# Normalised residual convolutions around a per-channel matrix inverse series

A Trainium2 kernel in raw Bass, and a series of changes to it. Each change is traced through the code, then its result is given.

The kernel runs eight batches through a software pipeline: `cycles` issues cycles 0 and 1, a `Fori` loop, and cycles `B - 2` and `B - 1` on each engine's own queue. The convolutions work on windows of 8 rows by 16 channels, in six groups of blocks; each group takes nine matmuls over high and low parts into `conv_ps[g % 2]`, which Activation drains with `conv_out`. Between them, each channel's 128 by 128 Gram matrix goes into `R_ps`, the powers of its scaled form less `ident` are copied out by `act_step`, and `pe_apply` multiplies the last power and sums of powers onto `V` and `VT` through `V_ps`, in two rounds of two chunks. The vector engine computes statistics, residuals and sums, Pool adds the powers and fills padding columns, and the DMA queues move windows and rows. Cumulative semaphores order the engines: `at(per, b, n)` is the count that batch `b` has reached after its own `n` increments.

## The inputs

The reference program's inputs, by name, type and shape:

~~~text
x: float32 [8, 16, 128, 128]
L0_conv_weights: float32 [16, 16, 3, 3]
L0_conv_biases: float32 [16]
L2_conv_weight: float32 [16, 16, 3, 3]
L3_conv_K: float32 [3, 3, 16, 16]
~~~

## The kernel

This version passes the check below. Parts that the changes do not touch are left out, as marked.

~~~python
import concourse.bass as bass
import numpy as np
from concourse import mybir
from contextlib import ExitStack
B, C, H, W = 8, 16, 128, 128
G = 8
GC = C // G
EPS = 1e-5
TAPS = 3
WIN = 8
OUT_ROWS = WIN - TAPS + 1
NBLK = -(-H // OUT_ROWS)
LAST_ROW = H + 1 - WIN
OP = OUT_ROWS * C
FULL = (NBLK - 1) * OUT_ROWS
SPLIT_G = [(0, 4), (4, 4), (8, 4), (12, 4), (16, 4), (20, 2)]
NG = len(SPLIT_G)
WN = TAPS * OP
NMAT = 4
ROUNDS = C // (2 * NMAT)
NCHK = C // NMAT
POWERS = 4
APPLIED = 4
K_IDENT = 0
K_SEL = K_IDENT + 128
K_RES = K_SEL + 128
K_TAP = K_RES + WN
K_HOT = K_TAP + TAPS * OUT_ROWS
K_EDGE = K_HOT + G
K_SHARE = K_EDGE + 4
K_ALL = K_SHARE + 4
def window_row(k):
    return OUT_ROWS * k - 1 if k < NBLK - 1 else LAST_ROW
# ... lines 34 to 62 left out
def at(per, b, n=0):
    return b * per + n
def wait(eng, sem, value):
    if isinstance(value, int) and value <= 0:
        return
    eng.wait_ge(sem, value)
def build(nc, x, w0, b0, w2, w3, consts, y, rows_dram):
    f32, f32r = mybir.dt.float32, mybir.dt.float32r
    ALU, ACT, AX = mybir.AluOpType, mybir.ActivationFunctionType, mybir.AxisListType
    ctx = ExitStack()
    with ctx:
        def sb(name, shape, dt=f32):
            return ctx.enter_context(nc.sbuf_tensor(name, shape, dt))
        def pb(name, shape):
            return ctx.enter_context(nc.psum_tensor(name, shape, f32))
        def sem(name):
            return ctx.enter_context(nc.semaphore(name))
# ... lines 80 to 97 left out
        class Conv:
            def __init__(self, name, weights, d=None):
                self.name = name
                self.weights = weights
# ... lines 102 to 124 left out
            def __init__(self, name, own, host):
                self.name, self.base = name, own.base
                self.win, self.d, self.out, self.w, self.scaled = host.win, host.d, host.out, host.w, host.scaled
                self.col = sb(f"col_{name}", [128, 16])
                self.mv = sb(f"mv_{name}", [128, 2, 2])
                self.bn = sb(f"bn_{name}", [128, NBLK // 3 + 1, 6])
                self.s_stat, self.s_sum, self.s_ve, self.s_sd = own.s_stat, own.s_sum, own.s_ve, own.s_sd
                self.s_fix, self.s_w, self.s_dh, self.s_dl = own.s_fix, own.s_w, own.s_dh, own.s_dl
                self.s_acc, self.s_out, self.s_chain = own.s_acc, own.s_out, own.s_chain
# ... lines 134 to 140 left out
        DN = sb("DN", [H, C, W])
# ... lines 142 to 144 left out
        x1_dram = nc.dram_tensor("x1_dram", (H, C, W), f32, kind="Internal").ap()
# ... lines 146 to 151 left out
        V = [sb(f"V{ch}", [128, NMAT, 128]) for ch in range(NCHK)]
        U = [sb(f"U{ch}", [128, NMAT, 128]) for ch in range(NCHK)]
# ... lines 154 to 201 left out
        SP_X, POOL_X = (0, 1, 2, 5), (3, 4)
        SP_Y, POOL_Y = (0, 2, 4, 5), (1, 3)
        def windows_of(groups):
            return sum(SPLIT_G[g][1] for g in groups)
# ... lines 206 to 211 left out
        def load_x(eng, b, g):
# ... lines 213 to 217 left out
            else:
                wait(eng, cA.s_dl, at(NG, b - 1, g + 1))
            k0, kn = SPLIT_G[g]
            for k in range(k0, k0 + kn):
# ... lines 222 to 226 left out
        def store_x1(sp, b):
            wait(sp, s_x1, at(16 * n_x1, b))
            second = isinstance(b, int) and b == 1
            out = (cA1 if second else cA).out
            for g, (k0, kn) in enumerate(SPLIT_G):
                sp.wait_ge(cA.s_out, at(NG, b, g + 1))
                regular = min(kn, NBLK - 1 - k0)
                rows = x1_dram[OUT_ROWS * k0:OUT_ROWS * (k0 + regular), :, :]
                sp.dma_start(rows.rearrange("(k r) c w -> (r c) k w", r=OUT_ROWS),
                             out[:, k0:k0 + regular, :]).then_inc(s_x1d, 16)
                if regular < kn:
                    first_row = FULL - (LAST_ROW + 1)
                    sp.dma_start(x1_dram[FULL:H, :, :].rearrange("h c w -> (h c) w"),
                                 out[first_row * C:OP, NBLK - 1, :]).then_inc(s_x1d, 16)
        def load_x1(sp, b):
            wait(sp, s_keep, at(1, b))
            wait(sp, s_U, at(NCHK, b - 1, 2))
            sp.wait_ge(s_x1d, at(16 * n_x1d, b, 16 * n_x1d))
            for c0 in (0, C // 2):
                sp.dma_start(x1[:, c0:c0 + C // 2, :], x1_dram[:, c0:c0 + C // 2, :]).then_inc(s_x1, 16)
        def store_x2(sp, b, ch):
            if ch == 0:
                wait(sp, cC.s_dl, at(NG, b))
            sp.wait_ge(s_x2, at(NCHK, b, ch + 1))
            cs = slice(NMAT * ch, NMAT * (ch + 1))
            sp.dma_start(rows_dram[1:H + 1, cs, :], x2[:, cs, :]).then_inc(s_xs, 16)
        def store_x2_edges(sp, b):
            sp.wait_ge(s_x2, at(NCHK, b, NCHK))
            sp.dma_start(rows_dram[0:1, :, :], x2[H - 1:H, :, :]).then_inc(s_xs, 16)
            sp.dma_start(rows_dram[H + 1:H + 2, :, :], x2[0:1, :, :]).then_inc(s_xs, 16)
        def load_x2(sp, b, g):
            if g == 0:
                wait(sp, cC.s_dl, at(NG, b))
                if isinstance(b, int) and b == 0:
                    sp.wait_ge(cA.s_dl, 2 * NG)
                sp.wait_ge(s_xs, at(16 * n_xs, b, 16 * n_xs))
            k0, kn = SPLIT_G[g]
            regular = min(kn, NBLK - 1 - k0)
            def windows(first_row, n):
                return bass.AP(tensor=rows_dram.tensor, offset=rows_dram.offset + first_row * C * W,
                               ap=[[W, WIN * C], [OUT_ROWS * C * W, n], [1, W]])
            sp.dma_start(cC.win[:, k0:k0 + regular, :], windows(OUT_ROWS * k0, regular))\
                .then_inc(s_first_C[g] if g < 2 else cC.s_win, 16)
            if regular < kn:
                sp.dma_start(cC.win[:, NBLK - 1:NBLK, :], windows(LAST_ROW + 1, 1)).then_inc(cC.s_win, 16)
        def windows_from_windows(sp, b):
            sp.wait_ge(cC.s_out, at(NG, b, NG))
            wait(sp, cD.s_dl, at(NG, b))
            o, w, last = cC.out, cD.win, NBLK - 1
            above = window_row(last) - OUT_ROWS * (last - 1)
            below = OUT_ROWS * last - (LAST_ROW + 1)
            sp.dma_start(w[C:C + OP, :, :], o[:, :, :]).then_inc(cD.s_win, 16)
            sp.dma_start(w[0:C, 1:last, :], o[OP - C:OP, 0:last - 1, :]).then_inc(cD.s_win, 16)
            sp.dma_start(w[0:C, last, :], o[above * C:(above + 1) * C, last - 1, :]).then_inc(cD.s_win, 16)
            sp.dma_start(w[(WIN - 1) * C:, 0:last - 1, :], o[0:C, 1:last, :]).then_inc(cD.s_win, 16)
            sp.dma_start(w[(WIN - 1) * C:, last - 1, :], o[below * C:(below + 1) * C, last, :])\
                .then_inc(cD.s_win, 16)
        TAIL = [(k0, k1, min(k1 // SPLIT_G[0][1] + 1, NG)) for k0, k1 in ((0, 9), (9, 18), (18, NBLK))]
        n_tail = [3, 3, 5]
        def windows_from_windows_last(sp):
            o, w, last = cC.out, cD.win, NBLK - 1
            wait(sp, cD.s_dl, at(NG, B - 1))
            for (k0, k1, groups), s in zip(TAIL, s_tail):
                sp.wait_ge(cC.s_out, at(NG, B - 1, groups))
                sp.dma_start(w[C:C + OP, k0:k1, :], o[:, k0:k1, :]).then_inc(s, 16)
                a0, a1 = max(k0, 1), min(k1, last)
# ... lines 293 to 298 left out
            sp.dma_start(w[(WIN - 1) * C:, last - 1, :], o[below * C:(below + 1) * C, last, :])\
                .then_inc(s_tail[-1], 16)
        def store_y(sp, b, groups=range(NG), done=None):
            done = done or s_y
            def rows(lo, hi):
                return y[bass.ds(b, 1), :, lo:hi, :].rearrange("b c h w -> (b h) c w")
            wait(sp, s_ycol, at(1, b, 1))
            if 0 in groups:
                sp.dma_start(rows(H - 1, H), cC.out[OP - C:OP, NBLK - 1, :]).then_inc(s_yrow, 16)
            for g in groups:
                k0, kn = SPLIT_G[g]
                wait(sp, cD.s_out, at(NG, b, g + 1))
                for k in reversed(range(k0, k0 + kn)):
                    if k < NBLK - 1:
# ... lines 313 to 316 left out
        def half_rsqrt(dve, link, inv, ve, sd, t):
            link(dve.reciprocal(t, sd))
            link(dve.scalar_tensor_tensor(t, ve, t, sd, ALU.mult, ALU.add))
            link(dve.reciprocal(inv, t))
        class Chain:
            def __init__(self, eng, s, per, b, done=0):
                self.eng, self.s, self.per, self.b, self.n = eng, s, per, b, done
            def __call__(self, ins):
                self.n += 1
                ins.then_inc(self.s, 1)
                self.eng.wait_ge(self.s, at(self.per, self.b, self.n))
        MEAN, NEG, VE, SD, T1, T2, INV, OUTB, DEV, ADD, SPARE, PART, SUM = 0, 1, 2, 3, 4, 5, 6, 7, 8, 10, 12, 13, 14
        def col(c, j, n=1, rows=128):
            return c.col[0:rows, j:j + n]
        NWIN_1, NWIN_2, NWIN_3 = 3, 8, 3
        NWIN = NWIN_1 + NWIN_2 + NWIN_3 + 2
        def is_tail(c, b):
            return c is cD and isinstance(b, int) and b == B - 1
        def shares(dve, link, c, b, main, last):
            rows, j = (OP, 2) if is_tail(c, b) else (128, 0)
            link(dve.tensor_tensor(col(c, PART, rows=rows), last, share[0:rows, j + 1:j + 2], ALU.mult))
            dve.scalar_tensor_tensor(col(c, SUM, rows=rows), main, share[0:rows, j:j + 1],
                                     col(c, PART, rows=rows), ALU.mult, ALU.add).then_inc(c.s_stat, 1)
        def win_stats_1(dve, c, b, *parts):
            n, last = (n_x3 if c is cD else n_x), NBLK // 3
            tail = is_tail(c, b)
            rows, src = (OP, cC.out) if tail else (128, c.win)
            for part in parts:
                turn = b if c is cD or (isinstance(b, int) and b == 0) else b - 1
                if c is cA1 and part < 2:
                    dve.wait_ge(*((s_xsp1, 16 * n_xs_sp), (s_xpool1, 16 * n))[part])
                elif c is cA and part == 0:
                    dve.wait_ge(s_xsp, at(16 * n_xs_sp, turn, 16 * n_xs_sp))
                elif not tail and c is not cA1 and part == (1 if c is cA else 0):
                    dve.wait_ge(c.s_win, at(16 * n, turn, 16 * n))
                for j in (range(3), range(3, 6), range(6, last), ())[part]:
                    if tail:
                        dve.wait_ge(cC.s_out, at(NG, b, (3 * j + 2) // SPLIT_G[0][1] + 1))
                    dve.bn_stats(c.bn[0:rows, j, :], src[:, 3 * j:3 * j + 3, :])
                if part == 2:
                    link = Chain(dve, c.s_chain, NWIN, b)
                    link(dve.bn_stats(c.bn[0:rows, last, :], src[:, NBLK - 1, :]))
                    dve.memset(col(c, SPARE), 0.0)
                    dve.bn_aggr(c.mv[0:rows, 0, :], c.bn[0:rows, 0:last, :])
                    link(dve.bn_aggr(c.mv[0:rows, 1, :], c.bn[0:rows, last, :]))
                if part == 3:
                    link = Chain(dve, c.s_chain, NWIN, b, NWIN_1 - 1)
                    shares(dve, link, c, b, c.mv[0:rows, 0, 0:1], c.mv[0:rows, 1, 0:1])
                    assert link.n == NWIN_1
# ... lines 366 to 393 left out
        def last_window(dve, c):
            return dve.tensor_scalar(c.win[:, NBLK - 1, :], c.win[:, NBLK - 1, :], edge_keep[:, 1:2],
                                     col(c, ADD + 1), ALU.mult, ALU.add)
        def win_stats_3(dve, c, b):
            link = Chain(dve, c.s_chain, NWIN, b, NWIN_1 + NWIN_2)
            dve.wait_ge(c.s_sum, at(2, b, 2))
            dve.tensor_scalar(col(c, VE), win_ps[:, 1:2], EPS, None, ALU.add).then_inc(c.s_ve, 1)
            dve.wait_ge(c.s_sd, at(1, b, 1))
            half_rsqrt(dve, link, col(c, INV), col(c, VE), col(c, SD), col(c, T1))
        def win_weights(dve, c, b):
            conv_weights(dve, Chain(dve, c.s_chain, NWIN, b, NWIN - 2), c, b, col(c, INV))
        def conv_weights(dve, link, c, b, inv):
            if c is not cA1:
                wait(dve, c.s_acc, at(NG, b))
            if c is cC and isinstance(b, int) and b == 0:
                dve.wait_ge(cA.s_acc, 2 * NG)
            link(dve.scalar_tensor_tensor(c.scaled[:, :], c.base[:, :], inv, residual, ALU.mult, ALU.add))
            link(dve.tensor_copy(c.w[:, 0, :], c.scaled[:, :]))
            dve.tensor_tensor(c.w[:, 1, :], c.scaled[:, :], c.w[:, 0, :].bitcast(f32), ALU.subtract)\
                .then_inc(c.s_w, 1)
        def low_parts(dve, c, b, g):
            k0, kn = SPLIT_G[g]
            dve.wait_ge(c.s_dh, at(NG, b, g + 1))
            dve.scalar_tensor_tensor(c.d[:, 1, k0:k0 + kn, 1:W + 1], c.win[:, k0:k0 + kn, :], col(c, MEAN),
                                     c.d[:, 0, k0:k0 + kn, 1:W + 1].bitcast(f32),
                                     ALU.subtract, ALU.subtract).then_inc(c.s_dl, 1)
        def high_parts(act, c, b, g):
            k0, kn = SPLIT_G[g]
            if c is cD:
                if isinstance(b, int) and b + 2 >= B:
                    act.wait_ge(cA.s_acc, at(NG, B))
                else:
                    act.wait_ge(cA.s_acc, at(NG, b + 2, g + 1))
            if is_tail(c, b) and g == 2:
                act.wait_ge(s_tail[1], 16 * n_tail[1])
            if is_tail(c, b) and g == 4:
                act.wait_ge(s_tail[2], 16 * n_tail[2])
            if is_tail(c, b) and g == 5:
                act.wait_ge(s_last, 1)
            if g == 0:
                act.wait_ge(c.s_fix, at(1, b, 1))
                if c is not cA1:
                    wait(act, c.s_acc, at(NG, b))
                if c is cC and isinstance(b, int) and b == 0:
                    act.wait_ge(cA.s_acc, 2 * NG)
                if c is cA:
                    wait(act, cD.s_acc, at(NG, b - 2))
            if c is cC and g < 2:
                act.wait_ge(s_first_C[g], at(16, b, 16))
            if c is cC and g == 2:
                act.wait_ge(c.s_win, at(16 * n_x2, b, 16 * n_x2))
            act.activation(c.d[:, 0, k0:k0 + kn, 1:W + 1], c.win[:, k0:k0 + kn, :], ACT.Identity,
                           bias=col(c, NEG)).then_inc(c.s_dh, 1)
        def win_mean(pe, c, b):
            rows = OP if is_tail(c, b) else 128
            pe.wait_ge(c.s_stat, at(2, b, 1))
            pe.matmul(win_ps[:, 0:1], same_group[0:rows, :], col(c, SUM, rows=rows), start=True, stop=True)\
                .then_inc(c.s_sum, 1)
        def win_var(pe, c, b):
            rows = OP if is_tail(c, b) else 128
            pe.wait_ge(c.s_stat, at(2, b, 2))
            pe.matmul(win_ps[:, 1:2], same_group[0:rows, :], col(c, SUM, rows=rows), start=True, stop=True)\
                .then_inc(c.s_sum, 1)
        def row_stats_1(dve, rows, st, s_bn, g0, g1):
            for g in range(g0, g1):
                ins = dve.bn_stats(st[:, g, :], rows[:, GC * g:GC * (g + 1), :])
            if g1 == G:
                ins.then_inc(s_bn, 1)
        def row_stats_2(dve, link, st, dev, s_bn, s_sum, t, b):
            mean = t[:, 0, :]
            halves = st[:, :, :].rearrange("p g (a t) -> p (g a) t", t=3)
            dve.wait_ge(s_bn, at(2, b, 1))
            dve.wait_ge(s_sum, at(2, b, 1))
            link(dve.tensor_reduce(mean, row_sums(st)[:, 0:2 * G].rearrange("p (g a) -> p g a", a=2), AX.X, ALU.add))
            d, sq = dev[:, 0, :], dev[:, 1, :]
            link(dve.tensor_tensor(d.rearrange("p (g a) -> p g a", a=2),
                                   halves[:, :, 1].rearrange("p (g a) -> p g a", a=2),
                                   mean.unsqueeze(2).broadcast_to([128, G, 2]), ALU.subtract))
            link(dve.scalar_tensor_tensor(sq, d, float(GC * W // 2), d, ALU.mult, ALU.mult))
            dve.tensor_tensor(sq, sq, halves[:, :, 2], ALU.add).then_inc(s_bn, 1)
        def row_sums(st):
            return row_ps[:, 0:4 * G] if st is not st_C else win_ps[:, 320:320 + 4 * G]
        def row_stats_3(dve, link, b):
            dve.wait_ge(sB_sum, at(2, b, 2))
            link(dve.tensor_reduce(tB[:, 4, :], row_sums(st)[:, 2 * G:4 * G].rearrange("p (g a) -> p g a", a=2),
                                   AX.X, ALU.add))
            dve.tensor_scalar(tB[:, 2, :], tB[:, 4, :], EPS, None, ALU.add).then_inc(sB_ve, 1)
        def row_mean(pe, st, s_bn, s_sum, b):
            pe.wait_ge(s_bn, at(2, b, 1))
            pe.matmul(row_sums(st)[:, 0:2 * G], ones_mean[:, :],
                      st[:, :, :].rearrange("p g (a t) -> p (g a) t", t=3)[:, :, 1],
                      start=True, stop=True).then_inc(s_sum, 1)
        def row_var(pe, st, dev, s_bn, s_sum, b):
            pe.wait_ge(s_bn, at(2, b, 2))
            pe.matmul(row_sums(st)[:, 2 * G:4 * G], ones_var[:, :], dev[:, 1, :], start=True, stop=True)\
                .then_inc(s_sum, 1)
        def conv_group(pe, c, b, g, prev, beside=False):
            k0, kn = SPLIT_G[g]
            if g == 0:
                pe.wait_ge(c.s_w, at(1, b, 1))
            pe.wait_ge(c.s_dl, at(NG, b, g + 1))
            if c is cC:
                pe.wait_ge(s_pad, at(NG, b, g + 1))
            if beside and g < 2:
                pe.wait_ge(s_V0, at(NCHK, b + 1, 2 + g + 1))
            elif g >= 2:
                pe.wait_ge(c.s_out, at(NG, b, g - 1))
            elif prev is not None:
                pe.wait_ge(prev[0].s_out, at(NG, prev[1], NG - 1 + g))
            n = 0
            for dx in range(TAPS):
                for wp, dp in ((0, 0), (0, 1), (1, 0)):
                    ins = pe.matmul(conv_ps[g % 2][0:OP, 0:kn, :], c.w[:, wp, dx * OP:(dx + 1) * OP],
                                    c.d[:, dp, k0:k0 + kn, dx:dx + W], start=n == 0, stop=n == 8)
                    n += 1
            ins.then_inc(c.s_acc, 1)
        def conv_out(act, c, b, g):
            k0, kn = SPLIT_G[g]
            act.wait_ge(c.s_acc, at(NG, b, g + 1))
            if g == 0:
# ... lines 514 to 517 left out
                if c is cC:
                    wait(act, cD.s_win, at(16 * n_x3, b))
                    wait(act, s_ycol, at(1, b))
                    wait(act, s_yrow, at(16, b))
                if c is cD:
                    wait(act, s_y, at(16 * n_y, b))
            wn = W - 1 if c is cD else W
            act.activation(c.out[:, k0:k0 + kn, 0:wn], conv_ps[g % 2][0:OP, 0:kn, 0:wn], ACT.Identity,
                           bias=col(c, OUTB, rows=OP)).then_inc(c.s_out, 1)
        def copy_column(pool, out, in_):
            p, *n = out.shape
            ones = ones_all[0:p, 0:int(np.prod(n))]
            if len(n) == 3:
                ones = ones.rearrange("p (a k o) -> p a k o", a=n[0], o=1)
            else:
                ones = ones.unsqueeze(2)
            return pool.tensor_tensor(out, in_, ones, ALU.mult)
        def y_column(pool, i):
            pool.wait_ge(cC.s_out, at(NG, i, NG))
            wait(pool, s_y, at(16 * n_y, i))
            copy_column(pool, cD.out[:, :, W - 1:W], cC.out[:, :, W - 1:W]).then_inc(s_ycol, 1)
        per_R = NCHK * POWERS
        per_V = NCHK * (APPLIED - 1)
        per_Vp = NCHK * APPLIED
        T_ps = [V_ps[0], V_ps[1], conv_ps[0], conv_ps[1]]
        def n_R(r, k, s):
            return 2 * POWERS * r + 2 * k + s + 1
        def n_V(r, j, s):
            return 2 * (APPLIED - 1) * r + 2 * j + s + 1
        def n_Vp(r, j, s):
            return 2 * APPLIED * r + 2 * j + s + 1
# ... lines 549 to 554 left out
            store_x2(sp, i, 0)
            store_x2(sp, i, 1)
            if nxt:
                store_x1(sp, i + 1)
                load_x1(sp, i + 1)
            store_x2(sp, i, 2)
            store_x2(sp, i, 3)
            store_x2_edges(sp, i)
            for g in range(NG):
                load_x2(sp, i, g)
            if prev:
                store_y(sp, i - 1)
        def pe_gram(pe, b, ch):
            s = ch % 2
            if ch >= 2:
                pe.wait_ge(s_E, at(NCHK, b, ch - 1))
            for m in range(NMAT):
                ins = pe.matmul(R_ps[s][:, m, :], DN[:, NMAT * ch + m, :], DN[:, NMAT * ch + m, :],
                                start=True, stop=True)
            ins.then_inc(s_Gr, 1)
        def pe_norms(pe, b, prev, nxt):
            wait(pe, s_x2, at(NCHK, b))
            for ch in range(NCHK):
                if ch == NCHK - 1:
                    pe_gram(pe, b, 0)
                pe.wait_ge(s_DN, at(NCHK, b, ch + 1))
                if ch >= 2:
                    if isinstance(b, int) and b < 2:
                        pe.wait_ge(cA.s_out, at(NG, 1, NG + ch - 3))
                    else:
                        pe.wait_ge(cD.s_out, at(NG, b - 2, NG + ch - 3))
                for m in range(NMAT):
                    ins = pe.transpose(T_ps[ch][:, m, :], DN[:, NMAT * ch + m, :], ident)
# ... lines 588 to 600 left out
        def products(pe, out, lhsT, rhs, done):
            for m in range(NMAT):
                ins = pe.matmul(out[:, m, :], lhsT[:, m, :], rhs[:, m, :], start=True, stop=True)
            ins.then_inc(done, 1)
        def pe_square(pe, b, r):
            for s in range(2):
                ch = 2 * r + s
                pe.wait_ge(s_R0, at(NCHK, b, ch + 1))
                products(pe, R_ps[s], RX[s], RX[s], s_Rp)
                pe.wait_ge(s_V0, at(NCHK, b, ch + 1))
                if r > 0:
                    pe.wait_ge(s_x2, at(NCHK, b, ch - 1))
                products(pe, V_ps[s], RX[s], V[ch], s_Vp)
        def pe_power(pe, b, r, k):
            for s in range(2):
                pe.wait_ge(s_R, at(per_R, b, n_R(r, k - 1, s)))
                products(pe, R_ps[s], (RY, RY, RZ)[k - 1][s], (RY, RY2, RZ)[k - 1][s], s_Rp)
        def pe_apply(pe, b, r, j):
            for s in range(2):
                ch = 2 * r + s
                if j == 1:
                    pe.wait_ge(s_R, at(per_R, b, n_R(r, POWERS - 1, s)))
                else:
                    pe.wait_ge((s_E, s_C3)[j - 2], at(NCHK, b, ch + 1))
                pe.wait_ge(s_V, at(per_V, b, n_V(r, j - 1, s)))
                products(pe, V_ps[s], (RZ2, RX, RC)[j - 1][s], V[ch] if j == 1 else VT[s], s_Vp)
        def pe_cycle(pe, i, prev, nxt, nxt2):
# ... lines 628 to 652 left out
            pe_power(pe, i, 1, 2)
            if not nxt:
                win_var(pe, cD, i - 1)
            pe_power(pe, i, 1, 3)
            pe_apply(pe, i, 1, 1)
            if prev and nxt:
                conv_group(pe, cD, i - 1, 0, beside)
            pe_apply(pe, i, 1, 2)
            pe_apply(pe, i, 1, 3)
            for g in range(1 if nxt else 0, NG):
                if prev:
                    conv_group(pe, cD, i - 1, g, beside)
                if nxt and g == 2:
                    row_mean(pe, st, sB_bn, sB_sum, i + 1)
                if nxt and g == 2 and not prev:
                    row_var(pe, st, dev, sB_bn, sB_sum, i + 1)
                if g == (3 if nxt else 2):
                    row_mean(pe, st_C, sC_bn, sC_sum, i)
                if nxt and g == 4 and prev:
                    row_var(pe, st, dev, sB_bn, sB_sum, i + 1)
                if g == (4 if nxt else 3):
                    row_var(pe, st_C, dev_C, sC_bn, sC_sum, i)
        def pe_end(pe):
            i = B - 1
            for g in range(NG):
                conv_group(pe, cC, i, g, (cD, i - 1))
            win_mean(pe, cD, i)
            win_var(pe, cD, i)
            for g in range(NG):
                conv_group(pe, cD, i, g, (cC, i))
        def act_sqrt(act, s_ve, s_sd, out, in_, b):
            act.wait_ge(s_ve, at(1, b, 1))
            act.activation(out, in_, ACT.Sqrt).then_inc(s_sd, 1)
        def act_norms(act, b, prev, nxt):
            for ch in range(NCHK):
                act.wait_ge(s_T, at(NCHK, b, ch + 1))
                act.activation(V[ch][:, :, :], T_ps[ch][:, :, :], ACT.Copy).then_inc(s_V0, 1)
            if isinstance(b, int) and b == 1:
                high_parts(act, cC, 0, 0)
                high_parts(act, cC, 0, 1)
            for g in range(NG):
                if prev and g < 2:
                    high_parts(act, cC, b - 1, 2 + 2 * g)
                    high_parts(act, cC, b - 1, 3 + 2 * g)
                if prev:
                    conv_out(act, cC, b - 1, g)
        def act_step(act, b, r, k, s):
            act.wait_ge(s_Rp, at(per_R, b, n_R(r, k, s)))
            act.activation((RY, RY2, RZ, RZ2)[k][s][:, :, :], R_ps[s][:, :, :], ACT.Copy).then_inc(s_R, 1)
        def act_U(act, b, ch):
            act.wait_ge(s_sc, at(1, b, 1))
            for m in range(NMAT):
                ins = act.activation(U[ch][:, m, :], V[ch][:, m, :], ACT.Copy,
                                     scale=scl[:, 3, NMAT * ch + m:NMAT * ch + m + 1])
            ins.then_inc(s_V0s, 1)
        def act_DN(act, b, ch):
            if ch == 0:
                act.wait_ge(sB_bn, at(2, b, 2))
                wait(act, s_Gr, at(NCHK, b))
            for g in range(ch * NMAT // GC, (ch + 1) * NMAT // GC):
                ins = act.activation(DN[:, GC * g:GC * (g + 1), :], x1[:, GC * g:GC * (g + 1), :], ACT.Identity,
                                     bias=tB[:, 0, g:g + 1], scale=-1.0)
            ins.then_inc(s_DN, 1)
        def win_sqrt(act, c, b):
            act_sqrt(act, c.s_ve, c.s_sd, col(c, SD), col(c, VE), b)
        def keep_x1(act, b):
            wait(act, s_xs, at(16 * n_xs, b))
            c1 = NMAT * NCHK // 2
            act.activation(x2[:, c1:C, :], x1[:, c1:C, :], ACT.Copy).then_inc(s_keep, 1)
        def act_cycle(act, i, prev, nxt, nxt2):
            act_norms(act, i, prev, nxt)
            for k in range(POWERS):
                act_step(act, i, 0, k, 0)
                if k == 0:
                    act_U(act, i, 0)
                act_step(act, i, 0, k, 1)
                if k == 0:
                    act_U(act, i, 1)
                if prev and nxt and k == 2:
                    win_sqrt(act, cA, i + 1)
            if prev and nxt:
                for g in range(NG):
                    high_parts(act, cA, i + 1, g)
            keep_x1(act, i)
            act_U(act, i, 2)
            act_U(act, i, 3)
            if prev and nxt:
                for g in range(NG):
                    conv_out(act, cA, i + 1, g)
                    if g == 4:
                        high_parts(act, cD, i - 1, 0)
                    if g == 5:
                        high_parts(act, cD, i - 1, 1)
                        win_sqrt(act, cD, i - 1)
            for k in range(POWERS):
                act_step(act, i, 1, k, 0)
                act_step(act, i, 1, k, 1)
                if k == 2 and not nxt:
                    win_sqrt(act, cD, i - 1)
            if prev:
                for g in range(2 if nxt else 0, NG):
                    high_parts(act, cD, i - 1, g)
            for g in range(NG):
                if prev:
                    conv_out(act, cD, i - 1, g)
                if nxt and g == 2:
                    act_DN(act, i + 1, 0)
                    act_DN(act, i + 1, 1)
                if nxt and g == 3:
                    act_DN(act, i + 1, 2)
                    act_DN(act, i + 1, 3)
                if nxt and g == 4:
                    act_sqrt(act, sB_ve, sB_sd, tB[:, 3, :], tB[:, 2, :], i + 1)
                if g == (4 if nxt else 3):
                    act_sqrt(act, sC_ve, sC_sd, col(cC, SD), col(cC, VE), i)
            if prev:
                high_parts(act, cC, i, 0)
                high_parts(act, cC, i, 1)
        def act_end(act):
            i = B - 1
            for g in range(2, NG):
                high_parts(act, cC, i, g)
            for g in range(NG):
                conv_out(act, cC, i, g)
            win_sqrt(act, cD, i)
            for g in range(NG):
                high_parts(act, cD, i, g)
            for g in range(NG):
                conv_out(act, cD, i, g)
        NROW_B = 4
        perB = NROW_B + 8
        perRC = 14
        def dve_norms(dve, b, prev, nxt):
# ... lines 786 to 815 left out
            link(dve.scalar_tensor_tensor(scl[:, 2, :].rearrange("p (g a) -> p g a", a=GC),
                                          scl[:, 1, :].rearrange("p (g a) -> p g a", a=GC), 0.5,
                                          tB[:, 4, :].unsqueeze(2).broadcast_to([128, G, GC]),
                                          ALU.mult, ALU.mult))
            dve.tensor_scalar(scl[:, 3, :], scl[:, 2, :], -1.0, None, ALU.mult).then_inc(s_sc, 1)
            if prev:
                dve_R0(dve, b, 1)
            assert link.n == perB, link.n
        def dve_R0(dve, b, ch):
            s = ch % 2
            dve.wait_ge(s_Gr, at(NCHK, b, ch + 1))
            if ch >= 2:
                dve.wait_ge(s_Vp, at(per_Vp, b, n_Vp(0, 2, s)))
            for m in range(NMAT):
                ins = dve.scalar_tensor_tensor(RX[s][:, m, :], R_ps[s][:, m, :],
                                               scl[:, 1, NMAT * ch + m:NMAT * ch + m + 1], ident,
                                               ALU.mult, ALU.subtract)
            ins.then_inc(s_R0, 1)
        def dve_step(dve, b, r, j, s):
            ch = 2 * r + s
            dve.wait_ge(s_Vp, at(per_Vp, b, n_Vp(r, j, s)))
            if j == 0:
                dve.wait_ge(s_V0s, at(NCHK, b, ch + 1))
                if ch == 0:
                    dve.wait_ge(s_sc, at(1, b, 1))
                for m in range(NMAT):
                    ins = dve.scalar_tensor_tensor(V[ch][:, m, :], V_ps[s][:, m, :],
                                                   scl[:, 2, NMAT * ch + m:NMAT * ch + m + 1],
                                                   U[ch][:, m, :], ALU.mult, ALU.add)
                ins.then_inc(s_V, 1)
            elif j < APPLIED - 1:
                dve.wait_ge(s_V, at(per_V, b, n_V(r, 0, s)))
                dve.tensor_tensor(VT[s][:, :, :], V_ps[s][:, :, :], V[ch][:, :, :], ALU.add).then_inc(s_V, 1)
            else:
                dve.wait_ge(s_U, at(NCHK, b, ch + 1))
                if ch == 0:
                    wait(dve, s_xs, at(16 * n_xs, b))
                dve.tensor_tensor(x2[:, NMAT * ch:NMAT * (ch + 1), :], V_ps[s][:, :, :],
                                  U[ch][:, :, :], ALU.add).then_inc(s_x2, 1)
        def dve_z_z2(dve, b, r):
            for s in range(2):
                dve.wait_ge(s_R, at(per_R, b, n_R(r, 3, s)))
                dve.tensor_tensor(RX[s][:, :, :], R_ps[s][:, :, :], RZ[s][:, :, :], ALU.add).then_inc(s_E, 1)
        def dve_rows_C_mean(dve, link, b):
            row_stats_2(dve, link, st_C, dev_C, sC_bn, sC_sum, tC, b)
            link(dve.tensor_tensor(pick[:, 0, :], tC[:, 0, :], onehot, ALU.mult))
            link(dve.tensor_reduce(col(cC, MEAN), pick[:, 0, :], AX.X, ALU.add))
            dve.tensor_scalar(col(cC, NEG), col(cC, MEAN), -1.0, None, ALU.mult).then_inc(cC.s_fix, 1)
            link(dve.tensor_copy(col(cC, OUTB), col(cC, MEAN)))
        def dve_rows_C_var(dve, link, b):
            dve.wait_ge(sC_sum, at(2, b, 2))
            link(dve.tensor_reduce(tC[:, 4, :], row_sums(st_C)[:, 2 * G:4 * G].rearrange("p (g a) -> p g a", a=2),
                                   AX.X, ALU.add))
            link(dve.tensor_tensor(pick[:, 1, :], tC[:, 4, :], onehot, ALU.mult))
            link(dve.tensor_reduce(col(cC, T2), pick[:, 1, :], AX.X, ALU.add))
            dve.tensor_scalar(col(cC, VE), col(cC, T2), EPS, None, ALU.add).then_inc(sC_ve, 1)
        def dve_rows_C_weights(dve, link, b):
            dve.wait_ge(sC_sd, at(1, b, 1))
            half_rsqrt(dve, link, col(cC, INV), col(cC, VE), col(cC, SD), col(cC, T1))
            conv_weights(dve, link, cC, b, col(cC, INV))
            assert link.n == perRC, link.n
        def dve_rows_B_end(dve, link, b):
            dve.wait_ge(sB_sd, at(1, b, 1))
            link(dve.reciprocal(tB[:, 5, :], tB[:, 3, :]))
            link(dve.tensor_tensor(tB[:, 1, :], tB[:, 2, :], tB[:, 5, :], ALU.mult))
            link(dve.tensor_tensor(tB[:, 4, :], tB[:, 1, :], tB[:, 3, :], ALU.add))
        def stationary(dve, c, dy):
# ... lines 883 to 891 left out
            if dy:
                dve.tensor_tensor(base, base, tmp, ALU.add).then_inc(s_toep, 1)
                dve.wait_ge(s_toep, n + 1)
        def dve_cycle(dve, i, prev, nxt, nxt2):
            middle = prev and nxt
            dve_norms(dve, i, prev, nxt)
            if middle:
                win_stats_1(dve, cA, i + 1, 2, 3)
            dve_step(dve, i, 0, 0, 0)
            if middle:
                win_stats_2(dve, cA, i + 1)
            dve_step(dve, i, 0, 0, 1)
            if middle:
                win_stats_3(dve, cA, i + 1)
            if not nxt:
                win_stats_1(dve, cD, i - 1, 0)
            dve_z_z2(dve, i, 0)
            dve_step(dve, i, 0, 1, 0)
            dve_step(dve, i, 0, 1, 1)
            if middle:
                win_weights(dve, cA, i + 1)
            if not nxt:
                win_stats_1(dve, cD, i - 1, 1)
            dve_step(dve, i, 0, 2, 0)
            dve_step(dve, i, 0, 2, 1)
            if middle:
                low_parts(dve, cA, i + 1, 0)
                dve_step(dve, i, 0, 3, 0)
                dve_step(dve, i, 0, 3, 1)
                for g in range(1, NG):
                    low_parts(dve, cA, i + 1, g)
                win_stats_1(dve, cD, i - 1, 0, 1, 2, 3)
# ... lines 924 to 931 left out
            else:
# ... lines 933 to 936 left out
                if nxt2:
                    win_stats_1(dve, cA, i + 2, 0)
            if not nxt:
                win_stats_1(dve, cD, i - 1, 2, 3)
            dve_step(dve, i, 1, 0, 0)
            if not nxt:
                win_stats_2(dve, cD, i - 1)
            dve_step(dve, i, 1, 0, 1)
            if not nxt:
                win_stats_3(dve, cD, i - 1)
                win_weights(dve, cD, i - 1)
            if nxt2:
                win_stats_1(dve, cA, i + 2, 1)
            if nxt:
                row_stats_1(dve, x2, st_C, sC_bn, 0, G // 2)
            dve_z_z2(dve, i, 1)
            dve_step(dve, i, 1, 1, 0)
            dve_step(dve, i, 1, 1, 1)
            if nxt:
                dve.wait_ge(s_x1, at(16 * n_x1, i + 1, 16 * n_x1))
                row_stats_1(dve, x1, st, sB_bn, 0, G // 2)
            else:
                low_parts(dve, cD, i - 1, 0)
            dve_step(dve, i, 1, 2, 0)
            dve_step(dve, i, 1, 2, 1)
            if prev:
                low_parts(dve, cD, i - 1, 1)
            dve_step(dve, i, 1, 3, 0)
            dve_step(dve, i, 1, 3, 1)
            if prev:
                low_parts(dve, cD, i - 1, 2)
# ... lines 968 to 1004 left out
        def pool_pads(pool, b, *groups):
            for g in groups:
                k0, kn = SPLIT_G[g]
                pool.wait_ge(cC.s_dl, at(NG, b, g + 1))
                d = cC.d[:, :, k0:k0 + kn, :]
                copy_column(pool, d[:, :, :, 0:1], d[:, :, :, W:W + 1].bitcast(f32))
                copy_column(pool, d[:, :, :, W + 1:W + 2], d[:, :, :, 1:2].bitcast(f32)).then_inc(s_pad, 1)
        def pool_add(pool, b, ch):
            pool.wait_ge(s_V, at(per_V, b, n_V(ch // 2, 0, ch % 2)))
            if ch == 2:
                pool.wait_ge(s_keep, at(1, b, 1))
            kept = x1 if ch < 2 else x2
            pool.tensor_tensor(U[ch][:, :, :], V[ch][:, :, :], kept[:, NMAT * ch:NMAT * (ch + 1), :],
                               ALU.add).then_inc(s_U, 1)
        def pool_powers(pool, b, r):
            def y_y2(s):
                pool.wait_ge(s_R, at(per_R, b, n_R(r, 1, s)))
                pool.tensor_tensor(RC[s][:, :, :], RY[s][:, :, :], RY2[s][:, :, :], ALU.add).then_inc(s_half, 1)
            def y_y2_z(s):
                pool.wait_ge(s_R, at(per_R, b, n_R(r, 2, s)))
                pool.wait_ge(s_half, at(NCHK, b, 2 * r + s + 1))
                pool.tensor_tensor(RC[s][:, :, :], RC[s][:, :, :], RZ[s][:, :, :], ALU.add).then_inc(s_C3, 1)
            y_y2(0)
            y_y2(1)
            y_y2_z(0)
            y_y2_z(1)
            pool_add(pool, b, 2 * r)
            pool_add(pool, b, 2 * r + 1)
        def pool_cycle(pool, i, prev, nxt, nxt2):
            if prev:
                pool_pads(pool, i - 1, 2, 3, 4, 5)
            pool_powers(pool, i, 0)
            if prev:
                y_column(pool, i - 1)
            if prev and nxt2:
                for g in POOL_X:
                    load_x(pool, i + 2, g)
            pool_powers(pool, i, 1)
            pool_pads(pool, i, 0, 1)
        def cycles(eng, cycle):
            cycle(eng, 0, False, True, True)
            cycle(eng, 1, True, True, True)
            with eng.Fori(2, B - 2) as i:
                cycle(eng, i, True, True, True)
            cycle(eng, B - 2, True, True, False)
            cycle(eng, B - 1, True, False, False)
        def load_taps(sp, c):
            sp.dma_start(c.compact[:, :, :, :].rearrange("p y x c -> p (y x c)"),
                         bass.AP(tensor=c.weights.tensor, offset=c.weights.offset,
                                 ap=[[0, WIN], [TAPS * TAPS * C, C], [1, TAPS * TAPS * C]]))\
                .then_inc(s_wld if c is cA else s_wrest, 16)
        @block.sync
        def _(sp):
# ... lines 1058 to 1175 left out
def kernel(x, L0_conv_weights, L0_conv_biases, L2_conv_weight, L3_conv_K):
    import concourse.bacc as bacc
    from concourse.bass_utils import run_bass_kernel_spmd
    def taps(w):
        return np.ascontiguousarray(w)
# ... lines 1181 to 1189 left out
    args = [nc.dram_tensor(n, a.shape, mybir.dt.from_np(a.dtype), kind="ExternalInput").ap()
            for n, a in arrays.items()]
    y = nc.dram_tensor("y", (B, C, H, W), mybir.dt.float32, kind="ExternalOutput").ap()
    rows_dram = nc.dram_tensor("rows_dram", (H + 2, C, W), mybir.dt.float32, kind="Internal").ap()
# ... lines 1194 to 1197 left out
~~~

## The check

Each version is built for the chip and then run in the instruction-level simulator with its race detector on. The run must end, and the outputs must be finite and agree with the reference within bounds. A version can fail by a data race (a PSUM bank conflict among them), a semaphore race, a deadlock, NaN or inf, wrong values, a read of memory that it has not written, or a refusal by the build. The simulator fills memory that was never written with NaN and refuses most reads of bytes that still belong to an earlier tile.

## Change 1, to the kernel above

~~~diff
--- before.py
+++ after.py
@@ -670,12 +670,15 @@
                     row_mean(pe, st_C, sC_bn, sC_sum, i)
                 if nxt and g == 4 and prev:
                     row_var(pe, st, dev, sB_bn, sB_sum, i + 1)
-                if g == (4 if nxt else 3):
+                if prev and g == (4 if nxt else 3):
                     row_var(pe, st_C, dev_C, sC_bn, sC_sum, i)
         def pe_end(pe):
             i = B - 1
             for g in range(NG):
-                conv_group(pe, cC, i, g, (cD, i - 1))
+                conv_group(pe, cC, i, g, (cD, i - 1, NG - 2))
+            for g in (NG - 2, NG - 1):
+                pe.wait_ge(cC.s_out, at(NG, i, g + 1))
+                conv_group(pe, cD, i - 1, g, None)
             win_mean(pe, cD, i)
             win_var(pe, cD, i)
             for g in range(NG):
@@ -687,6 +690,8 @@
             for ch in range(NCHK):
                 act.wait_ge(s_T, at(NCHK, b, ch + 1))
                 act.activation(V[ch][:, :, :], T_ps[ch][:, :, :], ACT.Copy).then_inc(s_V0, 1)
+                if isinstance(b, int) and b == 1 and ch == 1:
+                    act_sqrt(act, sC_ve, sC_sd, col(cC, SD), col(cC, VE), 0)
             if isinstance(b, int) and b == 1:
                 high_parts(act, cC, 0, 0)
                 high_parts(act, cC, 0, 1)
@@ -720,6 +725,7 @@
             c1 = NMAT * NCHK // 2
             act.activation(x2[:, c1:C, :], x1[:, c1:C, :], ACT.Copy).then_inc(s_keep, 1)
         def act_cycle(act, i, prev, nxt, nxt2):
+            middle = prev and nxt
             act_norms(act, i, prev, nxt)
             for k in range(POWERS):
                 act_step(act, i, 0, k, 0)
@@ -728,7 +734,7 @@
                 act_step(act, i, 0, k, 1)
                 if k == 0:
                     act_U(act, i, 1)
-                if prev and nxt and k == 2:
+                if prev and nxt and k == 1:
                     win_sqrt(act, cA, i + 1)
             if prev and nxt:
                 for g in range(NG):
~~~

The change skips `row_var` for `st_C` in the first cycle, adds two `cD` groups to `pe_end`, adds an `act_sqrt` to `act_norms`, and issues `cA`'s `win_sqrt` one step earlier. Two things are to be checked: whether `sC_sum` still reaches each count when its own batch's sums are written, and whether `cD.s_acc` counts each group of each batch exactly once.

`row_mean` and `row_var` each add one to `sC_sum`, so a batch owes two. In cycle 0 `prev` is False and `nxt` is True: `row_mean` for `st_C` still issues at `g == 3`, but `row_var` at `g == 4` is skipped, and the count stands at 1. `dve_rows_C_var` for batch 0 waits for `at(2, 0, 2)`, which is 2, before it raises `sC_ve`. Activation, in cycle 0 at `g == 4`, waits in `act_sqrt` for `sC_ve` at 1. The next increment of `sC_sum` is cycle 1's `row_mean`, and ahead of it stands `pe_power(pe, i, 1, 2)`, which needs `s_R` at 16 + 11 = 27. Cycle 0 gave 16; the other `act_step` copies queue behind the parked `act_sqrt`. The circle is closed.

`pe_cycle` at `i = B - 1` already issues all six `cD` groups of batch `B - 2`, bringing `cD.s_acc` to 42. `pe_end` repeats two, making 44, while `conv_out` of batch 7's group 0 waits for 43. That second fault lies after the loop, so cycle 0 stops first.

Verdict: it deadlocks.

Result: the version deadlocked.

~~~text
DeadlockException: Deadlock detected!
simulate(): machine quiescent with 30 timeline(s) still parked — deadlock:
  core 0 I-1292: parked on SemWait { wait: SyncWait { sync_type: semaphore, id: 156, ant_name: Some("rows_C_var"), wait_mode: sem_ge_imm, wait_value: Some(1), wait_reg: None }, receive_overhead_ns: 8 }
  core 0 I-1294: parked on DeviceAcquire { device: Engine { engine: Activation, component: WAIT_STAGE }, role: OTHER, parts: DeviceParts { mask: 65535, mode: 0 } }
  core 0 I-1296: parked on DeviceAcquire { device: Engine { engine: Activation, component: WAIT_STAGE }, role: OTHER, parts: DeviceParts { mask: 65535, mode: 0 } }
  core 0 I-1298: parked on DeviceAcquire { device: Engine { engine: Activation, component: WAIT_STAGE }, role: OTHER, parts: DeviceParts { mask: 65535, mode: 0 } }
[cut]
~~~

## Change 2, to the kernel above

~~~diff
--- before.py
+++ after.py
@@ -666,16 +666,19 @@
                     row_mean(pe, st, sB_bn, sB_sum, i + 1)
                 if nxt and g == 2 and not prev:
                     row_var(pe, st, dev, sB_bn, sB_sum, i + 1)
-                if g == (3 if nxt else 2):
+                if prev and g == (3 if nxt else 2):
                     row_mean(pe, st_C, sC_bn, sC_sum, i)
                 if nxt and g == 4 and prev:
                     row_var(pe, st, dev, sB_bn, sB_sum, i + 1)
-                if g == (4 if nxt else 3):
+                if prev and g == (4 if nxt else 3):
                     row_var(pe, st_C, dev_C, sC_bn, sC_sum, i)
         def pe_end(pe):
             i = B - 1
             for g in range(NG):
-                conv_group(pe, cC, i, g, (cD, i - 1))
+                conv_group(pe, cC, i, g, (cD, i - 1, NG - 2))
+            for g in (NG - 2, NG - 1):
+                pe.wait_ge(cC.s_out, at(NG, i, g + 1))
+                conv_group(pe, cD, i - 1, g, None)
             win_mean(pe, cD, i)
             win_var(pe, cD, i)
             for g in range(NG):
@@ -687,6 +690,8 @@
             for ch in range(NCHK):
                 act.wait_ge(s_T, at(NCHK, b, ch + 1))
                 act.activation(V[ch][:, :, :], T_ps[ch][:, :, :], ACT.Copy).then_inc(s_V0, 1)
+                if isinstance(b, int) and b == 1 and ch == 1:
+                    act_sqrt(act, sC_ve, sC_sd, col(cC, SD), col(cC, VE), 0)
             if isinstance(b, int) and b == 1:
                 high_parts(act, cC, 0, 0)
                 high_parts(act, cC, 0, 1)
@@ -720,6 +725,7 @@
             c1 = NMAT * NCHK // 2
             act.activation(x2[:, c1:C, :], x1[:, c1:C, :], ACT.Copy).then_inc(s_keep, 1)
         def act_cycle(act, i, prev, nxt, nxt2):
+            middle = prev and nxt
             act_norms(act, i, prev, nxt)
             for k in range(POWERS):
                 act_step(act, i, 0, k, 0)
~~~

The change skips `row_mean` and `row_var` for `st_C` in the first cycle, adds two `cD` groups of batch `B - 2` to `pe_end`, and adds an `act_sqrt` for `cC` to `act_norms`. Two things are to be checked: whether each `conv_out` of `cD` is released by `cD.s_acc` only after its own group's matmuls, and whether batch 0 still gets the `sC_sum` increments that its waits require.

At `i = B - 1`, `nxt` is False, so `range(1 if nxt else 0, NG)` issues all six `cD` groups of batch 6 and brings `cD.s_acc` to 7 * 6 = 42. `pe_end` then repeats groups 4 and 5, which makes 44 before batch 7's own groups. `conv_out` for batch 7 waits for 43 and 44 on groups 0 and 1, so both would be released without their matmuls. This fault stands in `pe_end`, behind every cycle.

`sC_sum` is raised by `row_mean` and `row_var` on `st_C`. With `prev` False, cycle 0 issues neither, and the count is 0. `dve_rows_C_mean` enters `row_stats_2`, which waits for `at(2, 0, 1)` = 1, and `dve_rows_C_var` needs 2 before it raises `sC_ve`. Activation therefore cannot get past cycle 0's two `act_sqrt` calls at `g == 4`, the second of which needs `sC_ve` at 1. The tensor engine's next `row_mean` on `st_C` is in cycle 1, behind `pe_power(pe, i, 1, 2)`, which needs `s_R` at 27. Cycle 0 gave 16, and the rest come from Activation. All three engines wait for one another.

Verdict: it deadlocks.

Result: the version deadlocked.

~~~text
DeadlockException: Deadlock detected!
simulate(): machine quiescent with 32 timeline(s) still parked — deadlock:
  core 0 I-1290: parked on SemWait { wait: SyncWait { sync_type: semaphore, id: 152, ant_name: Some("rows_B_var"), wait_mode: sem_ge_imm, wait_value: Some(2), wait_reg: None }, receive_overhead_ns: 8 }
  core 0 I-1292: parked on DeviceAcquire { device: Engine { engine: Activation, component: WAIT_STAGE }, role: OTHER, parts: DeviceParts { mask: 65535, mode: 0 } }
  core 0 I-1294: parked on DeviceAcquire { device: Engine { engine: Activation, component: WAIT_STAGE }, role: OTHER, parts: DeviceParts { mask: 65535, mode: 0 } }
  core 0 I-1296: parked on DeviceAcquire { device: Engine { engine: Activation, component: WAIT_STAGE }, role: OTHER, parts: DeviceParts { mask: 65535, mode: 0 } }
[cut]
~~~

## Change 3, to the kernel above

~~~diff
--- before.py
+++ after.py
@@ -567,7 +567,7 @@
         def pe_gram(pe, b, ch):
             s = ch % 2
             if ch >= 2:
-                pe.wait_ge(s_E, at(NCHK, b, ch - 1))
+                pe.wait_ge(s_R, at(per_R, b, n_R(0, POWERS - 1, s)))
             for m in range(NMAT):
                 ins = pe.matmul(R_ps[s][:, m, :], DN[:, NMAT * ch + m, :], DN[:, NMAT * ch + m, :],
                                 start=True, stop=True)
@@ -852,10 +852,6 @@
                     wait(dve, s_xs, at(16 * n_xs, b))
                 dve.tensor_tensor(x2[:, NMAT * ch:NMAT * (ch + 1), :], V_ps[s][:, :, :],
                                   U[ch][:, :, :], ALU.add).then_inc(s_x2, 1)
-        def dve_z_z2(dve, b, r):
-            for s in range(2):
-                dve.wait_ge(s_R, at(per_R, b, n_R(r, 3, s)))
-                dve.tensor_tensor(RX[s][:, :, :], R_ps[s][:, :, :], RZ[s][:, :, :], ALU.add).then_inc(s_E, 1)
         def dve_rows_C_mean(dve, link, b):
             row_stats_2(dve, link, st_C, dev_C, sC_bn, sC_sum, tC, b)
             link(dve.tensor_tensor(pick[:, 0, :], tC[:, 0, :], onehot, ALU.mult))
@@ -905,7 +901,6 @@
                 win_stats_3(dve, cA, i + 1)
             if not nxt:
                 win_stats_1(dve, cD, i - 1, 0)
-            dve_z_z2(dve, i, 0)
             dve_step(dve, i, 0, 1, 0)
             dve_step(dve, i, 0, 1, 1)
             if middle:
@@ -949,7 +944,6 @@
                 win_stats_1(dve, cA, i + 2, 1)
             if nxt:
                 row_stats_1(dve, x2, st_C, sC_bn, 0, G // 2)
-            dve_z_z2(dve, i, 1)
             dve_step(dve, i, 1, 1, 0)
             dve_step(dve, i, 1, 1, 1)
             if nxt:
@@ -1024,9 +1018,14 @@
                 pool.wait_ge(s_R, at(per_R, b, n_R(r, 2, s)))
                 pool.wait_ge(s_half, at(NCHK, b, 2 * r + s + 1))
                 pool.tensor_tensor(RC[s][:, :, :], RC[s][:, :, :], RZ[s][:, :, :], ALU.add).then_inc(s_C3, 1)
+            def z_z2(s):
+                pool.wait_ge(s_R, at(per_R, b, n_R(r, 3, s)))
+                pool.tensor_tensor(RX[s][:, :, :], RZ[s][:, :, :], RZ2[s][:, :, :], ALU.add).then_inc(s_E, 1)
             y_y2(0)
             y_y2(1)
             y_y2_z(0)
+            z_z2(0)
+            z_z2(1)
             y_y2_z(1)
             pool_add(pool, b, 2 * r)
             pool_add(pool, b, 2 * r + 1)
~~~

The change moves the sum into `RX[s]` from the vector engine to Pool, reading `RZ2[s]` in place of `R_ps[s]`, and has `pe_gram` wait on `s_R` instead of `s_E`. Two things are to be checked: whether the `s_R` count covers the last read of `R_ps[s]` before `pe_gram` overwrites it, and whether Pool's accesses to `RX`, `RZ` and `RZ2` are ordered against every other engine's.

In round 0 `act_step` runs `k` from 0 to 3 with `s` 0, then 1, so `s_R` reaches `16 * b + 7 + s` when `R_ps[s]` has been copied to `RZ2[s]`. `n_R(0, POWERS - 1, s)` is that count. `dve_R0` had read the Gram matrix before `s_R0` let `pe_square` write `R_ps[s]`, and the read in `dve_z_z2` is gone. The wait covers the last read.

`z_z2(s)` waits for `n_R(r, 3, s)`, so `RZ[s]` and `RZ2[s]` are written. That count also needs `pe_power` at `k` 3, queued behind the `pe_square` matmuls that read `RX[s]`; the Trainium skill's TensorE page says matmuls complete in program order. `pe_apply` at `j == 2` reads `RX[s]` after `s_E` at `4 * b + ch + 1`, the order in which Pool raises it. `dve_R0` for chunk `2 + s` waits for that product through `s_Vp`, and the next round's copies into `RZ` and `RZ2` follow from its `s_R0`. Across batches, `pe_gram` follows `pe_apply(pe, i, 1, 2)`, and `dve_R0` awaits `s_Gr`. Every access is ordered.

Verdict: it passes the check.

Result: the version passed the check.

## Change 4, to the kernel above

~~~diff
--- before.py
+++ after.py
@@ -567,7 +567,7 @@
         def pe_gram(pe, b, ch):
             s = ch % 2
             if ch >= 2:
-                pe.wait_ge(s_E, at(NCHK, b, ch - 1))
+                pe.wait_ge(s_R, at(per_R, b, n_R(0, POWERS - 1, s)))
             for m in range(NMAT):
                 ins = pe.matmul(R_ps[s][:, m, :], DN[:, NMAT * ch + m, :], DN[:, NMAT * ch + m, :],
                                 start=True, stop=True)
~~~

The change makes `pe_gram`, for chunks 2 and 3, wait on the first round's last `s_R` count instead of on `s_E`. Two things are to be checked: whether `dve_z_z2` has finished reading `R_ps[s]` before `pe_gram` writes it, and whether the count from `n_R(0, POWERS - 1, s)` stands for `act_step`'s last copy out of that same `R_ps[s]`.

For chunk 2, `s` is 0 and the new wait asks for `s_R` at `16 * b + 7`, since `n_R(0, POWERS - 1, 0)` is 0 + 6 + 0 + 1. `dve_z_z2(dve, b, 0)` waits for the same count, and only then reads all of `R_ps[0]` in its `tensor_tensor` into `RX[0]`; it raises `s_E` when that read is done. One Activation increment thus releases both the vector engine's read and the tensor engine's Gram matmuls into `R_ps[0]`. `pe_gram` no longer names `s_E`, the count that stands for the end of the read. Both cover all 128 partitions of the same 4 * 128 fp32 values. The Trainium skill's PSUM page states that such a write and read in one bank and quadrant collide, raise an error and spoil the read.

Counted within a batch, `act_step` raises `s_R` to 1 through 8 in round 0, and 7 and 8 are its `k` 3 copies for `s` 0 and 1. The awaited count does stand for Activation's last copy out of `R_ps[s]`. The call of `pe_gram` for chunk 2 is in lines left out, but for that chunk the old wait on `s_E`, and the wait in `dve_R0` on the `j` 2 product beside `s_Gr`, have work to do only if `pe_gram` stands ahead of `pe_apply` at `j == 2`, which awaits the same `s_E` counts. The vector engine's read is then the one left unordered: a data race on `R_ps[0]`.

Verdict: it fails with a data race.

Result: the version failed with a data race.

~~~text
PsumBankConflict: PSUM bank conflict (core 0): PE WRITE(R_ps0) and the earlier DVE READ(R_ps0) both use PSUM bank 2, partitions 0-31, and nothing orders them: the earlier instruction is DVE instruction #144 and engine PE is only synchronized with DVE instructions through #143. Two engines may not access one 2048-byte PSUM bank within the same 32-partition quadrant at the same time, reads included and whether or not their bytes overlap (here partitions 0-127 on DVE and 0-127 on PE): the bank is one single-ported RAM per partition and the hardware does not arbitrate. On trn2 the NEFF runs to completion and NRT reports TRAINIUM_NC_ERROR_TYPE_PSUM_COLLISION (NRT_EXEC_COMPLETED_WITH_ERR, code 1004), a colliding read can return corrupted data and a colliding Activation or DVE write is mostly dropped; measured for every pairing of a PE write, an Activation read or write and a DVE read or write in one block, clean across quadrants and across banks. Order the two with a semaphore wait, or put them on different banks. (neuron-cc's scheduler fences such pairs, in a pass concourse does not run; Tile serializes the accesses to each PSUM bank.)
[cut]
~~~

## Change 5, on top of change 3

~~~diff
--- before.py
+++ after.py
@@ -567,7 +567,7 @@
         def pe_gram(pe, b, ch):
             s = ch % 2
             if ch >= 2:
-                pe.wait_ge(s_R, at(per_R, b, n_R(0, POWERS - 1, s)))
+                pe.wait_ge(s_E, at(NCHK, b, ch - 1))
             for m in range(NMAT):
                 ins = pe.matmul(R_ps[s][:, m, :], DN[:, NMAT * ch + m, :], DN[:, NMAT * ch + m, :],
                                 start=True, stop=True)
~~~

The change makes `pe_gram`, for chunks 2 and 3, wait again on `s_E`, which Pool's `z_z2` now increments, instead of on `s_R`. Two things are to be checked: whether Pool can reach `z_z2` without needing work that the tensor engine issues after `pe_gram`, and whether the awaited `s_E` count implies that `act_step` has finished its last read of `R_ps[s]`.

`pe_gram` for chunks 2 and 3 now needs `s_E` at `4 * b + 1` and `4 * b + 2`, raised by `z_z2(0)` and `z_z2(1)` of round 0. On Pool, `y_y2(0)`, `y_y2(1)`, `y_y2_z(0)` and these two need batch counts 3, 4, 5, 7 and 8 of `s_R`. The wait being replaced already needs 7, so the call `pe_power` with `k` 3, which issues both `s`, stands ahead of `pe_gram`. Before them Pool runs `pool_pads(pool, i - 1, 2, 3, 4, 5)`. Activation issues these copies after all six `conv_out` of `cC` for batch `i - 1`; those need `conv_group`, which waits for every `s_pad` count. The pads are thus finished before such a copy exists, and Pool needs nothing from behind `pe_gram`.

Each batch adds four to `s_E`, two per round, so `4 * b + 1 + s` stands for `z_z2(s)` of round 0. That instruction waited for `s_R` at `16 * b + 7 + s`, raised by `act_step` with `k` 3 when it had copied `R_ps[s]` into `RZ2[s]`. The last read precedes the Gram write.

Verdict: it passes the check.

Result: the version passed the check.
